# A change to a kernel

A Trainium2 kernel in raw Bass. Each change is traced through the code before it is run; then its result is given, and at the end why.

## The inputs

From the reference program:

~~~python
kernel_name = 'mk_conv_seq_d4_conv_nchw16_r4_045031'
~~~

The reference program's inputs, by name, type and shape:

~~~text
x: float32 [16, 16, 32, 32]
L0_conv_pn_g: float32 [1024]
L0_conv_pn_b: float32 [1024]
L0_conv_Wqk_p: float32 [1024, 2048]
L0_conv_Wv_p: float32 [1024, 1024]
L0_conv_conv_p_w: float32 [128, 1, 3, 3]
L0_conv_conv_p_b: float32 [128]
L0_conv_Wout_p: float32 [1024, 1024]
L0_conv_pln_g: float32 [1024]
L0_conv_pln_b: float32 [1024]
L0_conv_Wqk_w: float32 [1024, 2048]
L0_conv_wn_g: float32 [16384]
L0_conv_wn_b: float32 [16384]
L0_conv_Wv_w: float32 [16384, 1024]
L0_conv_conv_w_w: float32 [128, 1, 3, 3]
L0_conv_conv_w_b: float32 [128]
L0_conv_Wout_w: float32 [1024, 16384]
L1_conv_w1: float32 [16, 16, 3, 3]
L1_conv_b1: float32 [16]
L1_conv_w2: float32 [16, 16, 3, 3]
L1_conv_b2: float32 [16]
L2_conv_w1: float32 [16, 16, 3, 3]
L2_conv_b1: float32 [16]
L2_conv_w2: float32 [16, 16, 3, 3]
L2_conv_b2: float32 [16]
L3_conv_alpha_param: float32 []
L3_conv_beta_param: float32 []
~~~

## The kernel

This version passes the check below. Parts that the changes do not touch are left out, as marked.

~~~python
from contextlib import ExitStack
import concourse.bass as bass
from concourse import mybir
F32 = mybir.dt.float32
ALU = mybir.AluOpType
ACT = mybir.ActivationFunctionType
AX = mybir.AxisListType
P = 128
B, C, S = 16, 16, 32
HEADS = 8
PS = 8
PPW = S // PS
TOK = B * PPW * PPW
PD = PS * PS * C
WD = S * S * C
DH = PD // HEADS
KC = PD // P
TT = TOK // P
NBLK = TT * HEADS
BL = B // TT
G = 4
RG = S // G
WP = S + 2
ROWF = WP * B
ROW = S * B
NSLOT = 4
SLOTF = KC * 1024
HALFF = SLOTF // 2
PREFIX = ["q", "V0", "V1", "V2", "V3", "V4", "k", "V5", "V6", "V7", "v", "wq", "V8", "V9", "wk", "V10", "o",
          "V11", "V12", "V13", "V14", "V15"]
NV = WD // P // KC
NO = WD // 1024
STEPS = 10
NCH = 4
CC = C // NCH
EARLY = 24
SLOTS = STEPS * NCH
LN_EPS, D_EPS, DT = 1e-5, 1e-6, 0.01
LN2 = 0.6931471805599453
NCONV = 4
WS = 2
EDGES = (0, 6, 12, 18, 24, 28, 32)
SLOTS_OF = tuple(e // WS for e in EDGES[1:])
WAVES = len(SLOTS_OF)
NPIECE = 4
QUAD = 32
def columns(w, layer):
    return (0 if w == 0 else EDGES[w] - 1 - layer), (S if w == WAVES - 1 else EDGES[w + 1] - 1 - layer)
CONV_INSIDE = {3: (0, 0), 4: (0, 1), 5: (0, 2), 6: (1, 0), 7: (1, 1), 8: (1, 2), 9: (2, 0), 10: (2, 1), 11: (2, 2),
               12: (3, 0), 13: (3, 2), 14: (4, 1), 15: (4, 3)}
CONV_AHEAD = {14: (4, 0)}
CONV_AFTER = {5: [(0, 3)], 8: [(1, 3)], 11: [(2, 3)], 12: [(3, 1)], 13: [(3, 3)], 14: [(4, 2)],
              15: [(5, layer) for layer in range(NCONV)]}
CONV_ORDER = [c for s_ in range(NO) for c in [d[s_] for d in (CONV_AHEAD, CONV_INSIDE) if s_ in d] + CONV_AFTER.get(s_, [])]
assert CONV_ORDER == [(w, layer) for w in range(WAVES) for layer in range(NCONV)]
def halo_rows(eng, copy, shifts, w, layer, source, waits, halo_sem):
    a_, b_ = columns(w, layer)
    src, halo = source
    at = slice(a_ * B, b_ * B)
    cols = lambda part, g0, g1, dw: src[part, g0:g1, a_ + dw:b_ + dw, :].rearrange("p g w b -> p g (w b)")
    for semaphore, count in waits:
        eng.wait_ge(semaphore, count)
    for dw in shifts:
        copy(halo[dw * QUAD:(dw + 1) * QUAD, 1:G, at], cols(slice(P - QUAD, P), 0, G - 1, dw)).then_inc(halo_sem, 1)
    for n, dw in enumerate(shifts):
        eng.wait_ge(halo_sem, (w * NCONV + layer) * 2 * len(shifts) + n + 1)
        copy(halo[dw * QUAD:dw * QUAD + C, 0:G - 1, at], cols(slice(0, C), 1, G, dw)).then_inc(halo_sem, 1)
def parts(x):
    return [(2, S)] if x < NCH - 1 else [(2, S // 2 + 1), (S // 2 + 1, S)]
def early_columns(half):
    return (EARLY, S) if half else (0, EARLY)
def conv_done(w, layer):
    return w * NCONV // 2 + layer // 2 + 1
PARAMS = [("pn_g", KC), ("pn_b", KC), ("pln_g", KC), ("pln_b", KC), ("wn_g", P), ("wn_b", P),
# ... lines 75 to 79 left out
    _at += _w
NPARAM = _at
UX = ((1, "SV"), (-1, "-SV"))
UY = ((0, "2DV"), (1, "DV"), (-1, "DV"))
UXY = ((2, "DS"), (1, "2DS"), (-1, "-2DS"), (-2, "-DS"))
UYY = ((0, "6DD"), (1, "4DD"), (-1, "4DD"), (2, "DD"), (-2, "DD"))
UXX = ((0, "-2SS"), (2, "SS"), (-2, "SS"))
MATS = ["SV", "-SV", "DV", "2DV", "SS", "-2SS", "DS", "2DS", "-2DS", "-DS", "DD", "4DD", "6DD"]
NF = (S - 2) * B
EDGE_BANK = (3, 4, 0, 1)
MIXED, OUTER, STEP = 2, 3, 7
ONE, MINUS_TWO, ALPHA, BETA = range(2 * len(MATS), 2 * len(MATS) + 4)
NVM = (BETA + 1) * S
TURNS = NCH - 1
SEL = 2 * S - RG
class Slot:
    def __init__(self, k):
        self.k, self.q, self.live = k, k % 2, 1 <= k <= SLOTS
        self.i, self.c = (k - 1) // NCH, (k - 1) % NCH
        self.first = self.i == 0
def build(nc, x_patch, x_window, x_conv, params, wqk_p, wv_p, wout_p, wqk_w, wv_w, wout_w,
          conv_band, conv_halo, vmats, edge, select, image, out):
    with ExitStack() as ctx:
        def sb(name, cols):
            return ctx.enter_context(nc.sbuf_tensor(name, [P, cols], F32))
        def sem(name):
            return ctx.enter_context(nc.semaphore(name))
# ... lines 107 to 119 left out
        bank = ctx.enter_context(nc.psum_tensor("bank", [P, 8, 512], F32))
        def par(name):
            a, b = COL[name]
            return prm[:, a:b]
# ... lines 124 to 140 left out
        at = [0]
        def sm(cols):
            at[0] += cols
            return small[:, at[0] - cols:at[0]]
# ... lines 145 to 153 left out
        dt_ab = sm(2)
        wft = sm(KC * 2 * B)
        ld_patch, ld_prm, ld_win, ld_img = sem("ld_patch"), sem("ld_prm"), sem("ld_win"), sem("ld_img")
        ld_half = [sem(f"ld_half{r}") for r in range(2 * NSLOT)]
        ld_band, ld_vm, ld_edge, ld_sel = sem("ld_band"), sem("ld_vm"), sem("ld_edge"), sem("ld_sel")
        pe = {n: sem("pe_" + n) for n in (
            "slot_used", "patch_mean", "patch_var", "win_mean", "pool", "win_var", "pl_mean", "pl_var", "qkv",
            "scores", "vt", "pt", "attn", "out", "ds", "conv", "fld1", "fld2", "fldxy", "step", "hn", "edge", "chunk")}
        ve = {n: sem("ve_" + n) for n in (
            "order", "consts", "patch_centred", "fl", "pool_sums", "win_sums", "win_centred", "win_sq_sums", "xw", "pl_sums",
            "pl_sq_sums", "pln", "negmax", "prob", "pf", "dsl", "stage", "conv", "bank_turn", "img",
            "clip1", "clipxy", "clip2", "slope", "outer", "khk", "khh", "u", "pad", "scales", "mats", "fin", "halo", "u_in", "band")}
        ac = {n: sem("ac_" + n) for n in (
            "order", "patch_sq", "patch_std", "fl", "win_sq", "win_std", "pl_std", "qkv", "vt", "exp", "pt", "rows",
            "wwk", "wv", "conv", "p2", "sqr", "sqxy", "lnw", "psq", "w15", "ln", "invk", "invh", "low", "high", "x3",
            "halo", "u_in")}
        po = {n: sem("po_" + n) for n in ("zero", "bandz", "padz", "cxy", "m", "num", "cross", "clip_k", "clip_h")}
        st_image, ld_u = sem("st_image"), [sem(f"ld_u{c}") for c in range(NCH)]
        ld_turn = [[sem(f"ld_turn{t}_{c}") for c in range(NCH)] for t in range(1, NCH)]
        ld_last, st_out = [sem(f"ld_last{n}") for n in range(NPIECE)], sem("st_out")
        block = ctx.enter_context(nc.Block())
        CB = (RG + 2) * C
        bands = reg_c[:, 0:3 * NCONV * CB].rearrange("p (m n) -> p m n", n=CB)
        hmats = xw[:, 0:2 * NCONV * P].rearrange("p (m n) -> p m n", n=P)
        NB, NH = 3 * NCONV * 3 * C, NCONV * C
# ... lines 179 to 181 left out
        def halo_source(layer):
            return (xa4, halo_of[0]) if layer % 2 == 0 else (xb4, halo_of[1])
        def halo_waits(w, layer):
            if layer == 0:
                return [(ve["stage"], SLOTS_OF[w]), (po["zero"], 4)]
            before = ve if layer % 2 == 0 else ac
            return [(before["conv"], conv_done(w, layer - 1))]
        la = [0]
        def arena(cols):
            la[0] += cols
            return ring[:, la[0] - cols:la[0]]
        u = [reg_a[:, x * ROWF:(x + 1) * ROWF] for x in range(3)] + [reg_g[:, 0:ROWF]]
        u3 = lambda c: u[c].rearrange("p (w b) -> p w b", b=B)
        x3 = arena(NCH * ROW).rearrange("p (x n) -> p x n", x=NCH)
        edge_m = arena(P)
        dual = lambda cols: [arena(cols) for _ in range(2)]
        vm, sel = arena(NVM), arena(C * SEL)
        turned = arena(TURNS * NCH * ROWF).rearrange("p (t c n) -> p t c n", t=TURNS, c=NCH)
        u_in = lambda c: u[c][:, B:(S + 1) * B]
        u_half = lambda c, half: u[c][:, B + early_columns(half)[0] * B:B + early_columns(half)[1] * B]
        f01, f34, mix = dual(2 * NF), dual(2 * NF), dual(NF)
        p2, cxy, cross, mxy, sqm, num, slope, lnw = (dual(NF) for _ in range(8))
        ab, den, inv_h, kh = dual(2 * NF), dual(2 * NF), dual(NF), dual(2 * NF)
        clip_k, clip_h, low = dual(NF), dual(NF), dual(NF)
        assert la[0] <= NSLOT * SLOTF
        def bank_set(q):
            return 5 - 5 * q
        def pair(q):
            return bank[:, bank_set(q):bank_set(q) + 2, 0:NF]
        def mat(n, quad):
            return vm[quad * QUAD:(quad + 1) * QUAD, n * S:(n + 1) * S]
        def half_ready(eng, k, h):
            eng.wait_ge(ld_half[2 * (k % NSLOT) + h], 16 * (k // NSLOT + 1))
        k1 = len(PREFIX)
        thin_kinds = [kind for kind in PREFIX if kind[0] in "Vw"]
        U_W = 2 * (max(thin_kinds.index("wq"), thin_kinds.index("wk")) + 1)
        U_V = 2 * len(thin_kinds)
        U_ALL = U_V + 2 * NO
        def released(k, h):
            kind = PREFIX[k] if k < k1 else None
            if kind in ("q", "k", "v"):
                return pe["qkv"], 4 * ("q", "k", "v").index(kind) + 2 * (h + 1)
            if kind == "o":
                return pe["out"], 2 * (h + 1)
            return pe["slot_used"], 2 * (thin_kinds.index(kind) if kind else len(thin_kinds) + k - k1) + h + 1
        @block.sync
        def _(sp):
# ... lines 229 to 257 left out
            sp.wait_ge(pe["slot_used"], U_ALL)
            sp.dma_start(vm[:, 0:ALPHA * S], vmats).then_inc(ld_vm, 16)
            sp.dma_start(sel, select).then_inc(ld_sel, 16)
            sp.dma_start(edge_m, edge).then_inc(ld_edge, 16)
# ... lines 262 to 269 left out
            def turn(c):
                for t in range(1, NCH):
                    cut_ = QUAD * t
                    sp.dma_start(turned[cut_:P, t - 1, c, :], u[c][0:P - cut_, :]).then_inc(ld_turn[t - 1][c], 16)
                    sp.dma_start(turned[0:cut_, t - 1, c, :], u[c][P - cut_:P, :]).then_inc(ld_turn[t - 1][c], 16)
# ... lines 275 to 289 left out
        def _(te):
            def all_sum(dst, src, ready, value, signal):
                te.wait_ge(ready, value)
                te.matmul(dst, ones[:, :], src, start=True, stop=True).then_inc(pe[signal], 1)
# ... lines 294 to 324 left out
            def v_slot(s):
                k = PREFIX.index(f"V{s}")
                thin(k, lambda c: xw[:, (s * KC + c) * B:(s * KC + c) * B + 2 * B], 7, 0, s == 0, False)
            def keep_busy(times):
                for _ in range(times):
                    te.matmul(bank[:, 6, :], ones[:, :], prm[:, 0:512], start=True, stop=True)
# ... lines 331 to 346 left out
            def w_slot(kind):
                te.wait_ge(ve["pln"], 1)
                thin(PREFIX.index(kind), lambda c: pln[:, c * 2 * B:(c + 1) * 2 * B], 6, 256 * ("wq", "wk").index(kind), True, True)
# ... lines 350 to 422 left out
            def conv(w, layer):
# ... lines 424 to 437 left out
                for dw in range(3):
                    te.matmul(out_(0, G), bands[:, layer * 3 + dw, C:C + P], src[:, :, a_ + dw:b_ + dw, :],
                              start=(dw == 0), stop=False, skip_group_check=True)
                te.wait_ge(ac["halo"], 2 * (w * NCONV + layer + 1))
                te.wait_ge(ve["halo"], 4 * (w * NCONV + layer + 1))
                te.matmul(out_(0, G - 1), hmats[0:6 * C, layer, :], halo[0:6 * C, 0:G - 1, a_ * B:b_ * B],
                          start=False, stop=True, skip_group_check=True)
                te.matmul(out_(G - 1, G), hmats[0:6 * C, layer + NCONV, :], halo[0:6 * C, G - 1, a_ * B:b_ * B],
                          start=False, stop=True, skip_group_check=True).then_inc(pe["conv"], 1)
            for s_ in range(NO):
                i, m = s_ // NSLOT, s_ % NSLOT
                te.wait_ge(ve["bank_turn"], s_ + 1)
                if s_ == SLOTS_OF[0]:
                    te.wait_ge(ve["band"], 2 * G + 3)
                if s_ in CONV_AHEAD:
                    conv(*CONV_AHEAD[s_])
# ... lines 454 to 466 left out
            def stencil(field, a, t, terms, n):
                off, m = terms[n]
                m = MATS.index(m) + (0 if a.first else len(MATS))
                whole = (u[a.c] if t == 0 else turned[:, t - 1, a.c, :]).rearrange("p (w b) -> p w b", b=B)
                for j in range(NCH):
                    at_ = slice(QUAD * ((j + t) % NCH), QUAD * ((j + t) % NCH + 1))
                    last = te.matmul(bank[QUAD * j:QUAD * (j + 1), field, 0:NF], mat(m, (j + t) % NCH), whole[at_, 2 + off:S + off, :],
                                     start=(n == 0), stop=(n == len(terms) - 1), skip_group_check=True)
                return last
            def add(to, m, from_, start, stop):
                for j in range(NCH):
                    at_ = slice(QUAD * j, QUAD * (j + 1))
                    last = te.matmul(bank[at_, to, 0:NF], mat(m, j), from_[at_, :], start=start, stop=stop, skip_group_check=True)
                return last
            def slot_step(k):
                now, old, older = Slot(k), Slot(k - 1), Slot(k - 2)
                if old.live:
                    te.wait_ge(ld_turn[2][old.c], 32 * (old.i + 1))
                    if old.k > 1:
                        te.wait_ge(ve["clip2"], old.k - 1)
                    stencil(OUTER + 1, old, 3, UYY, 0)
                    stencil(MIXED, old, 2, UXY, 2)
                    if old.k > 1:
                        te.wait_ge(ve["clip2"], old.k - 1)
                    stencil(OUTER, old, 1, UXX, 0)
                    stencil(MIXED, old, 2, UXY, 3).then_inc(pe["fldxy"], 1)
                if older.live:
                    te.wait_ge(ve["outer"], older.k)
                    add(bank_set(older.q) + 1, ONE, ab[older.q][:, 0:NF], True, False)
                if old.live:
                    stencil(OUTER + 1, old, 3, UYY, 1)
                if older.live:
                    add(bank_set(older.q) + 1, ONE, ab[older.q][:, NF:2 * NF], False, False)
                if old.live:
                    stencil(OUTER + 1, old, 3, UYY, 2)
                    stencil(OUTER, old, 1, UXX, 1)
                if older.live:
                    te.wait_ge(po["cross"], older.k)
                    add(bank_set(older.q) + 1, MINUS_TWO, cross[older.q], False, True).then_inc(pe["hn"], 1)
                if old.live:
                    stencil(OUTER + 1, old, 3, UYY, 3)
                if now.live:
                    te.wait_ge(ld_turn[1][now.c], 32 * (now.i + 1))
                    if now.k > 1:
                        te.wait_ge(ve["clipxy"], now.k - 1)
                    stencil(MIXED, now, 2, UXY, 0)
                if old.live:
                    stencil(OUTER, old, 1, UXX, 2)
                    stencil(OUTER + 1, old, 3, UYY, 4).then_inc(pe["fld2"], 1)
                if now.live:
                    stencil(MIXED, now, 2, UXY, 1)
                    te.wait_ge(ld_turn[0][now.c], 32 * (now.i + 1))
                    if now.k > 2:
                        te.wait_ge(ve["khk"], now.k - 2)
                    stencil(bank_set(now.q), now, 1, UY, 0)
                if older.live:
                    te.wait_ge(po["clip_k"], older.k)
                    if older.k > 1:
                        te.wait_ge(ve["u"], older.k - 1)
                    add(STEP, ALPHA, clip_k[older.q], True, False)
                if now.live:
                    if now.k > 2:
                        te.wait_ge(ve["khh"], now.k - 2)
                    elif now.k == 2:
                        te.wait_ge(ac["u_in"], 2)
                    stencil(bank_set(now.q) + 1, now, 2, UX, 0)
                    stencil(bank_set(now.q), now, 1, UY, 1)
                if older.live:
                    te.wait_ge(po["clip_h"], older.k)
                    add(STEP, BETA, clip_h[older.q], False, True).then_inc(pe["step"], 1)
                if now.live:
                    stencil(bank_set(now.q) + 1, now, 2, UX, 1)
                    stencil(bank_set(now.q), now, 1, UY, 2).then_inc(pe["fld1"], 1)
            te.wait_ge(ld_vm, 16)
            te.wait_ge(ve["mats"], 2)
            for k in range(1, SLOTS + 2):
                slot_step(k)
            te.wait_ge(ld_edge, 16)
            for x in range(NCH):
                if x == NCH - 1:
                    slot_step(SLOTS + 2)
                if x < 2:
                    te.wait_ge(ve["clip2"], SLOTS)
                else:
                    te.wait_ge(ve["khk"], SLOTS - 1)
                    te.wait_ge(ve["khh"], SLOTS - 1)
                te.wait_ge(ve["u"], SLOTS - NCH + x + 1)
                for n, (a_, b_) in enumerate(parts(x)):
                    te.matmul(bank[:, EDGE_BANK[x] + n, 0:(b_ - a_) * B], edge_m, u[x][:, a_ * B:b_ * B],
                              start=True, stop=True).then_inc(pe["edge"], 1)
        @block.vector
        def _(v):
            n_order = [0]
            def then(ins):
                n_order[0] += 1
                ins.then_inc(ve["order"], 1)
                v.wait_ge(ve["order"], n_order[0])
            def kb(row, k):
                return row.unsqueeze(1).to_broadcast([P, k, row.shape[1]])
# ... lines 566 to 704 left out
            for n in range(2):
                taps = band_of[n].rearrange("p (m n) -> p m n", n=3 * C)
                for j in range(G):
                    q0, r = j * QUAD, 2 * j + n
                    o = bands[q0:q0 + QUAD, :, r * C:(r + 3) * C]
                    if n:
                        v.wait_ge(ve["band"], j + 1)
                        v.tensor_tensor(o, o, taps[q0:q0 + QUAD], ALU.add).then_inc(ve["band"], 1)
                    else:
                        v.tensor_copy(o, taps[q0:q0 + QUAD]).then_inc(ve["band"], 1)
            v.wait_ge(ac["wv"], 1)
            wv_s, w0, t1, t2 = (reg_b[:, 256 * n:256 * n + 256] for n in range(4))
# ... lines 717 to 725 left out
            v.tensor_tensor(wft, t1, t2, ALU.add).then_inc(ve["bank_turn"], NSLOT)
            v.wait_ge(po["bandz"], 2)
            for o, which in ((hmats[0:6 * C, 0:NCONV, P - C:P], "even"), (hmats[0:6 * C, 0:NCONV, 0:C], "odd"),
                             (hmats[0:6 * C, NCONV:, 0:C], "odd")):
                v.tensor_scalar(o, halo_in, par(which)[0:6 * C], None, ALU.mult).then_inc(ve["band"], 1)
            def conv(w, layer):
                a_, b_ = columns(w, layer)
                v.wait_ge(pe["conv"], w * NCONV + layer + 1)
                xv = xa4[:, :, 1 + a_:1 + b_, :]
                v.scalar_tensor_tensor(
                    xv, bank[:, layer % 2, 0:G * (b_ - a_) * B].rearrange("p (g w b) -> p g w b", g=G, b=B),
                    par("conv_b")[:, layer:layer + 1], xv, ALU.add, ALU.add).then_inc(ve["conv"], 1)
            for n in ("alpha", "beta"):
                then(v.scalar_tensor_tensor(par(n), par(n), -1.0, par(n), ALU.mult, ALU.max))
            v.tensor_scalar(dt_ab, prm[:, COL["alpha"][0]:COL["beta"][1]], DT, None, ALU.mult).then_inc(ve["scales"], 1)
            def halo_and_conv(w, layer):
                halo_rows(v, v.tensor_copy, (1, 2), w, layer, halo_source(layer), halo_waits(w, layer), ve["halo"])
                if layer % 2:
                    conv(w, layer)
            for s_ in range(NO):
# ... lines 746 to 749 left out
                v.wait_ge(pe["slot_used"], U_V + 2 * (s_ + 1))
                tr = reg_b[:, 1024 + 256 * m:1024 + 256 * (m + 1)]
                v.transpose(tr, bank[:, 4 + m, 0:256]).then_inc(ve["bank_turn"], 1)
                v.wait_ge(ve["bank_turn"], s_ + NSLOT + 1)
                xv = xa4[:, :, 1 + WS * s_:1 + WS * (s_ + 1), :]
                got = tr.rearrange("p (g w b) -> p g w b", g=G, b=2 * B)[:, :, :, 0:B]
                v.tensor_tensor(xv, xv, got, ALU.add).then_inc(ve["stage"], 1)
                for w, layer in CONV_AFTER.get(s_, ()):
                    halo_and_conv(w, layer)
            def slot_step(k):
                now, old, older = Slot(k), Slot(k - 1), Slot(k - 2)
                two = lambda a_: a_.rearrange("p (x n) -> p x n", x=2)
                if old.live:
                    v.wait_ge(ac["p2"], old.k)
                    v.wait_ge(ac["sqr"], old.k)
                    v.scalar_tensor_tensor(slope[old.q], pair(old.q)[:, 1, :], 1.0, p2[old.q], ALU.add, ALU.add).then_inc(ve["slope"], 1)
                    v.wait_ge(pe["fld2"], old.k)
                    v.tensor_scalar(two(f34[old.q]), bank[:, OUTER:OUTER + 2, 0:NF], 10.0, -10.0, ALU.min, ALU.max).then_inc(ve["clip2"], 1)
                    v.wait_ge(ve["clip2"], old.k)
                    v.scalar_tensor_tensor(two(ab[old.q]), pair(old.q), 1.0, two(f34[old.q]), ALU.add, ALU.mult).then_inc(ve["outer"], 1)
                if now.live:
                    v.wait_ge(pe["fld1"], now.k)
                    v.tensor_scalar(two(f01[now.q]), pair(now.q), 10.0, -10.0, ALU.min, ALU.max).then_inc(ve["clip1"], 1)
                    v.wait_ge(pe["fldxy"], now.k)
                    v.tensor_scalar(mix[now.q], bank[:, MIXED, 0:NF], 10.0, -10.0, ALU.min, ALU.max).then_inc(ve["clipxy"], 1)
                if older.live:
                    v.wait_ge(ac["high"], older.k)
                    if older.first:
                        v.wait_ge(ac["x3"], older.k)
                    inner = u[older.c][:, 2 * B:S * B]
                    v.scalar_tensor_tensor(inner, bank[:, STEP, 0:NF], DT, inner, ALU.subtract, ALU.add).then_inc(ve["u"], 1)
                if old.live:
                    v.wait_ge(po["num"], old.k)
                    v.wait_ge(ac["invk"], old.k)
                    v.tensor_tensor(kh[old.q][:, 0:NF], num[old.q], pair(old.q)[:, 0, :], ALU.mult).then_inc(ve["khk"], 1)
                if older.live:
                    if older.k <= SLOTS - NCH:
                        v.wait_ge(ve["u"], older.k)
                        image_ = u3(older.c)
                        v.tensor_copy(image_[:, 1:S + 1:S - 1, :], image_[:, 2:S:S - 3, :]).then_inc(ve["pad"], 1)
                if old.live:
                    v.wait_ge(pe["hn"], old.k)
                    v.wait_ge(ac["invh"], old.k)
                    v.tensor_tensor(kh[old.q][:, NF:2 * NF], pair(old.q)[:, 1, :], inv_h[old.q], ALU.mult).then_inc(ve["khh"], 1)
            v.wait_ge(ld_vm, 16)
            for n, m in enumerate((ALPHA, BETA)):
                v.tensor_scalar(vm[:, m * S:(m + 1) * S], vm[:, ONE * S:(ONE + 1) * S], dt_ab[:, n:n + 1], None, ALU.mult).then_inc(ve["mats"], 1)
            v.wait_ge(po["padz"], 2)
            for x in range(1, NCH, 2):
                v.wait_ge(pe["chunk"], x + 1)
                v.tensor_copy(u_half(x, 1), bank[:, 4 + x, 0:(S - EARLY) * B]).then_inc(ve["u_in"], 1)
            v.wait_ge(ve["scales"], 1)
            def finish(x):
                v.wait_ge(ac["x3"], x + 1)
                x3c = x3[:, x, :].rearrange("p (w b) -> p w b", b=B)
                for n, (a_, b_) in enumerate(parts(x)):
                    v.wait_ge(pe["edge"], x + n + 1)
                    got = bank[:, EDGE_BANK[x] + n, 0:(b_ - a_) * B].rearrange("p (w b) -> p w b", b=B)
                    inner = x3c[:, a_ - 1:b_ - 1, :]
                    v.scalar_tensor_tensor(inner, got, 0.7, inner, ALU.mult, ALU.add).then_inc(ve["fin"], 1)
                    w0, w1 = (0 if a_ == 2 else S - 1), (S if b_ == S else 1)
                    step, from_ = max(w1 - w0 - 1, 1), (b_ - a_ - 1 if a_ > 2 else 0)
                    rim = x3c[:, w0:w1:step, :]
                    v.scalar_tensor_tensor(rim, got[:, from_::max(b_ - a_ - 1, 1), :] if w1 - w0 > 1 else got[:, from_:from_ + 1, :], 0.7,
                                           rim, ALU.mult, ALU.add).then_inc(ve["fin"], 1)
            for k in range(1, SLOTS + 2):
                slot_step(k)
            for x in range(NCH - 1):
                finish(x)
            slot_step(SLOTS + 2)
            finish(NCH - 1)
        @block.scalar
        def _(a):
            a.dma_start(prm[:, :], params).then_inc(ld_prm, 16)
            nc.scalar.preload_act_table_set("sqrt_and_others")
            a.wait_ge(ve["consts"], 1)
            for h in range(2):
                at_h = slice(h * KC * TOK // 2, (h + 1) * KC * TOK // 2)
                a.wait_ge(ve["patch_centred"], h + 1)
                a.activation(reg_b[:, at_h], reg_a[:, at_h], ACT.Square).then_inc(ac["patch_sq"], 1)
            a.wait_ge(pe["patch_var"], 1)
            a.activation(rstd_p, bank[:, 1, 0:TOK], ACT.Sqrt, bias=eps_ln, scale=1.0 / PD).then_inc(ac["patch_std"], 1)
            a.wait_ge(ld_prm, 16)
            for c in range(KC):
                a.wait_ge(ve["fl"], c + 1)
                a.activation(fl[:, c, :], fl[:, c, :], ACT.Identity, bias=par("pn_b")[:, c:c + 1]).then_inc(ac["fl"], 1)
            a.wait_ge(ve["win_centred"], 1)
            a.activation(reg_g[:, :], xw[:, 0:P * B], ACT.Square).then_inc(ac["win_sq"], 1)
            for n in range(4):
                if n == 1:
                    a.wait_ge(pe["pl_var"], 1)
                    a.activation(pl_rstd, bank[:, 1, 0:B], ACT.Sqrt, bias=eps_ln, scale=1.0 / PD).then_inc(ac["pl_std"], 1)
                if n == 2:
                    a.wait_ge(pe["win_var"], 1)
                    a.activation(wrstd, bank[:, 2, 0:B], ACT.Sqrt, bias=eps_ln, scale=1.0 / WD).then_inc(ac["win_std"], 1)
                a.wait_ge(pe["qkv"], n + 1)
                a.activation(reg_c[:, n * 512:(n + 1) * 512], bank[:, 4 + n % 2, :], ACT.Copy).then_inc(ac["qkv"], 1)
            a.wait_ge(po["zero"], 1)
            a.dma_start(xa4[:, :, 1:S + 1, :], x_conv.rearrange("p (g w b) -> p g w b", g=G, b=B)).then_inc(ld_img, 16)
            for n in range(4):
# ... lines 850 to 878 left out
            for w, layer in CONV_ORDER:
                a_, b_ = columns(w, layer)
                halo_rows(a, lambda o, i: a.activation(o, i, ACT.Copy), (0,), w, layer, halo_source(layer),
                          halo_waits(w, layer), ac["halo"])
                if layer % 2:
                    continue
                a.wait_ge(pe["conv"], w * NCONV + layer + 1)
                a.activation(xb4[:, :, 1 + a_:1 + b_, :],
                             bank[:, layer % 2, 0:G * (b_ - a_) * B].rearrange("p (g w b) -> p g w b", g=G, b=B),
                             ACT.Relu, bias=par("conv_b")[:, layer:layer + 1]).then_inc(ac["conv"], 1)
            def slot_step(k):
                now, old, older = Slot(k), Slot(k - 1), Slot(k - 2)
                if old.live:
                    a.wait_ge(ve["clip1"], old.k)
                    a.activation(pair(old.q), f01[old.q].rearrange("p (x n) -> p x n", x=2), ACT.Square).then_inc(ac["sqr"], 1)
                    a.wait_ge(ve["clipxy"], old.k)
                    a.activation(sqm[old.q], mix[old.q], ACT.Square).then_inc(ac["sqxy"], 1)
                    a.wait_ge(ve["slope"], old.k)
                    a.activation(lnw[old.q], slope[old.q], ACT.Ln, bias=D_EPS).then_inc(ac["lnw"], 1)
                    a.wait_ge(ve["slope"], old.k)
                    a.activation(den[old.q][:, 0:NF], slope[old.q], ACT.Square).then_inc(ac["psq"], 1)
                    a.wait_ge(ac["lnw"], old.k)
                    a.activation(den[old.q][:, NF:2 * NF], lnw[old.q], ACT.Exp, bias=LN2, scale=1.5).then_inc(ac["w15"], 1)
                if older.live:
                    a.wait_ge(pe["step"], older.k)
                    a.activation(low[older.q], bank[:, STEP, 0:NF], ACT.Relu, bias=DT, scale=-1.0).then_inc(ac["low"], 1)
                if old.live:
                    a.wait_ge(ac["psq"], old.k)
                    a.wait_ge(ac["w15"], old.k)
                    a.activation(den[old.q], den[old.q], ACT.Ln, bias=D_EPS).then_inc(ac["ln"], 1)
                if older.live:
                    a.wait_ge(ac["low"], older.k)
                    a.activation(bank[:, STEP, 0:NF], low[older.q], ACT.Relu, bias=2 * DT, scale=-1.0).then_inc(ac["high"], 1)
                if now.live:
                    a.wait_ge(ve["clip1"], now.k)
                    a.activation(p2[now.q], f01[now.q][:, 0:NF], ACT.Square).then_inc(ac["p2"], 1)
                if old.live:
                    a.wait_ge(ve["outer"], old.k)
                    a.wait_ge(ac["ln"], old.k)
                    a.activation(pair(old.q)[:, 0, :], den[old.q][:, 0:NF], ACT.Exp, scale=-1.0).then_inc(ac["invk"], 1)
                    a.wait_ge(ac["ln"], old.k)
                    a.activation(inv_h[old.q], den[old.q][:, NF:2 * NF], ACT.Exp, scale=-1.0).then_inc(ac["invh"], 1)
            a.wait_ge(po["padz"], 2)
            for x in range(0, NCH, 2):
                a.wait_ge(pe["chunk"], x + 1)
                a.activation(u_half(x, 1), bank[:, 4 + x, 0:(S - EARLY) * B], ACT.Copy).then_inc(ac["u_in"], 1)
            for x in range(NCH):
                a.wait_ge(ld_u[x], 16)
                a.wait_ge((ve if x % 2 else ac)["u_in"], x // 2 + 1)
                a.activation(x3[:, x, :], u_in(x), ACT.Copy, scale=0.3).then_inc(ac["x3"], 1)
            for k in range(1, SLOTS + 3):
                slot_step(k)
        @block.gpsimd
        def _(p):
            p.memset(xa[:, :], 0.0).then_inc(po["zero"], 1)
            p.wait_ge(pe["scores"], 4)
            p.memset(reg_d[:, :], 0.0).then_inc(po["zero"], 1)
            p.wait_ge(ve["img"], TT)
            p.memset(bands, 0.0).then_inc(po["bandz"], 1)
            p.wait_ge(po["bandz"], 1)
            p.dma_start(band_in, conv_band).then_inc(ld_band, 16)
            p.dma_start(reg_g[0:6 * C, NB:NB + NH], conv_halo).then_inc(ld_band, 16)
            p.wait_ge(pe["slot_used"], U_V)
            p.memset(hmats, 0.0).then_inc(po["bandz"], 1)
            p.memset(reg_e[:, :], 0.0).then_inc(po["zero"], 1)
            p.wait_ge(ve["pf"], 4)
            p.memset(reg_f[:, :], 0.0).then_inc(po["zero"], 1)
            p.memset(reg_a[:, :], 0.0).then_inc(po["padz"], 1)
            p.wait_ge(ve["band"], 2 * G + 3)
            p.memset(reg_g[:, :], 0.0).then_inc(po["padz"], 1)
            def slot_step(k):
                now, old = Slot(k), Slot(k - 1)
                if old.live:
                    p.wait_ge(ve["clipxy"], old.k)
                    p.wait_ge(po["cxy"], old.k)
                    p.tensor_tensor(cross[old.q], cxy[old.q], mix[old.q], ALU.mult).then_inc(po["cross"], 1)
                    p.wait_ge(ve["clip2"], old.k)
                    p.tensor_tensor(mxy[old.q], f34[old.q][:, 0:NF], f34[old.q][:, NF:2 * NF], ALU.mult).then_inc(po["m"], 1)
                    p.wait_ge(ac["sqxy"], old.k)
                    p.wait_ge(po["m"], old.k)
                    p.tensor_tensor(num[old.q], mxy[old.q], sqm[old.q], ALU.subtract).then_inc(po["num"], 1)
                if now.live:
                    p.wait_ge(ve["clip1"], now.k)
                    p.tensor_tensor(cxy[now.q], f01[now.q][:, 0:NF], f01[now.q][:, NF:2 * NF], ALU.mult).then_inc(po["cxy"], 1)
                if old.live:
                    p.wait_ge(ve["khk"], old.k)
                    p.tensor_scalar(clip_k[old.q], kh[old.q][:, 0:NF], 5.0, -5.0, ALU.min, ALU.max).then_inc(po["clip_k"], 1)
                    p.wait_ge(ve["khh"], old.k)
                    p.tensor_scalar(clip_h[old.q], kh[old.q][:, NF:2 * NF], 5.0, -5.0, ALU.min, ALU.max).then_inc(po["clip_h"], 1)
            for k in range(1, SLOTS + 2):
                slot_step(k)
    return nc
def vertical_operators(np):
    sv = np.eye(S) * 2 + np.eye(S, k=1) + np.eye(S, k=-1)
    dv = np.eye(S, k=1) - np.eye(S, k=-1)
    edge = np.eye(S)
    edge[0], edge[S - 1] = edge[1], edge[S - 2]
    ops = {"SV": sv / 8, "DV": dv / 8, "SS": sv @ sv / 64, "DS": dv @ sv / 64, "DD": dv @ dv / 64}
    def op(name):
        factor = name[:-2]
        return {"": 1, "-": -1}.get(factor) or int(factor), ops[name[-2:]]
    mats = [(op(n)[0] * op(n)[1]).T for n in MATS] + [(op(n)[0] * op(n)[1] @ edge).T for n in MATS] + [np.eye(S), -2 * np.eye(S)]
    return (np.tile(np.concatenate(mats, 1), (NCH, 1)).astype(np.float32), np.kron(np.eye(CC), edge.T).astype(np.float32))
def kernel(**inputs):
# ... lines 983 to 1003 left out
    d["conv_band"] = np.tile(conv_w[:, :, :, ::-1, :].transpose(2, 0, 4, 3, 1).reshape(C, 3 * NCONV * 3 * C), (RG, 1))
# ... lines 1005 to 1008 left out
    cols = {
# ... lines 1010 to 1015 left out
        "conv_b": np.tile(conv_b.T, (RG, 1)),
# ... lines 1017 to 1029 left out
    for n in ("x_patch", "x_window", "x_conv", "params", "wqk_p", "wv_p", "wout_p", "wqk_w", "wv_w", "wout_w",
# ... lines 1031 to 1033 left out
        args.append(nc.dram_tensor(n, arrays[n].shape, F32, kind="ExternalInput").ap())
    args.append(nc.dram_tensor("image", (C * S, EARLY * B), F32).ap())
    args.append(nc.dram_tensor("out", (NCH * P, ROW), F32, kind="ExternalOutput").ap())
# ... lines 1037 to 1041 left out
~~~

## The check

Each version is built for the chip and then run in the instruction-level simulator with its race detector on. The run must end, and the outputs must be finite and agree with the reference within bounds. A version can fail by a data race, a semaphore race, a deadlock, NaN or inf, wrong values, a read of memory that it has not written, or a refusal by the build. The simulator fills memory that was never written with NaN and refuses most reads of bytes that still belong to an earlier tile.

## Change 1, to the kernel above

~~~diff
--- before.py
+++ after.py
@@ -86,7 +86,7 @@
 UXX = ((0, "-2SS"), (2, "SS"), (-2, "SS"))
 MATS = ["SV", "-SV", "DV", "2DV", "SS", "-2SS", "DS", "2DS", "-2DS", "-DS", "DD", "4DD", "6DD"]
 NF = (S - 2) * B
-EDGE_BANK = (3, 4, 0, 1)
+EDGE_BANK = (2, 0, 1, 3)
 MIXED, OUTER, STEP = 2, 3, 7
 ONE, MINUS_TWO, ALPHA, BETA = range(2 * len(MATS), 2 * len(MATS) + 4)
 NVM = (BETA + 1) * S
@@ -162,7 +162,7 @@
         ve = {n: sem("ve_" + n) for n in (
             "order", "consts", "patch_centred", "fl", "pool_sums", "win_sums", "win_centred", "win_sq_sums", "xw", "pl_sums",
             "pl_sq_sums", "pln", "negmax", "prob", "pf", "dsl", "stage", "conv", "bank_turn", "img",
-            "clip1", "clipxy", "clip2", "slope", "outer", "khk", "khh", "u", "pad", "scales", "mats", "fin", "halo", "u_in", "band")}
+            "clip1", "clipxy", "clip2", "slope", "outer", "khk", "khh", "u", "pad", "scales", "mats", "fin", "shift", "halo", "u_in", "band")}
         ac = {n: sem("ac_" + n) for n in (
             "order", "patch_sq", "patch_std", "fl", "win_sq", "win_std", "pl_std", "qkv", "vt", "exp", "pt", "rows",
             "wwk", "wv", "conv", "p2", "sqr", "sqxy", "lnw", "psq", "w15", "ln", "invk", "invh", "low", "high", "x3",
@@ -204,6 +204,7 @@
         ab, den, inv_h, kh = dual(2 * NF), dual(2 * NF), dual(NF), dual(2 * NF)
         clip_k, clip_h, low = dual(NF), dual(NF), dual(NF)
         assert la[0] <= NSLOT * SLOTF
+        halves = (slice(0, NF // 2), slice(NF // 2, NF))
         def bank_set(q):
             return 5 - 5 * q
         def pair(q):
@@ -473,11 +474,14 @@
                     last = te.matmul(bank[QUAD * j:QUAD * (j + 1), field, 0:NF], mat(m, (j + t) % NCH), whole[at_, 2 + off:S + off, :],
                                      start=(n == 0), stop=(n == len(terms) - 1), skip_group_check=True)
                 return last
-            def add(to, m, from_, start, stop):
+            def add(to, m, from_, start, stop, cols=slice(0, NF)):
                 for j in range(NCH):
                     at_ = slice(QUAD * j, QUAD * (j + 1))
-                    last = te.matmul(bank[at_, to, 0:NF], mat(m, j), from_[at_, :], start=start, stop=stop, skip_group_check=True)
+                    last = te.matmul(bank[at_, to, cols], mat(m, j), from_[at_, cols], start=start, stop=stop, skip_group_check=True)
                 return last
+            def edge_of(x):
+                te.wait_ge(ve["u"], SLOTS - NCH + x + 1)
+                te.matmul(bank[:, EDGE_BANK[x], 0:NF], edge_m, u[x][:, 2 * B:S * B], start=True, stop=True).then_inc(pe["edge"], 1)
             def slot_step(k):
                 now, old, older = Slot(k), Slot(k - 1), Slot(k - 2)
                 if old.live:
@@ -519,6 +523,10 @@
                     if now.k > 2:
                         te.wait_ge(ve["khk"], now.k - 2)
                     stencil(bank_set(now.q), now, 1, UY, 0)
+                if old.k == SLOTS:
+                    te.wait_ge(ld_edge, 16)
+                    te.wait_ge(ve["clipxy"], SLOTS)
+                    edge_of(0)
                 if older.live:
                     te.wait_ge(po["clip_k"], older.k)
                     if older.k > 1:
@@ -541,19 +549,32 @@
             te.wait_ge(ve["mats"], 2)
             for k in range(1, SLOTS + 2):
                 slot_step(k)
-            te.wait_ge(ld_edge, 16)
-            for x in range(NCH):
-                if x == NCH - 1:
-                    slot_step(SLOTS + 2)
-                if x < 2:
-                    te.wait_ge(ve["clip2"], SLOTS)
-                else:
-                    te.wait_ge(ve["khk"], SLOTS - 1)
-                    te.wait_ge(ve["khh"], SLOTS - 1)
-                te.wait_ge(ve["u"], SLOTS - NCH + x + 1)
-                for n, (a_, b_) in enumerate(parts(x)):
-                    te.matmul(bank[:, EDGE_BANK[x] + n, 0:(b_ - a_) * B], edge_m, u[x][:, a_ * B:b_ * B],
-                              start=True, stop=True).then_inc(pe["edge"], 1)
+            last = Slot(SLOTS)
+            te.wait_ge(ve["khk"], SLOTS - 1)
+            edge_of(1)
+            te.wait_ge(ve["clip2"], SLOTS)
+            for n, cols in enumerate(halves):
+                te.matmul(bank[:, EDGE_BANK[last.c] + n, 0:NF // 2], edge_m, u[last.c][:, 2 * B:S * B][:, cols],
+                          start=True, stop=False, skip_group_check=True)
+            te.wait_ge(ve["outer"], SLOTS)
+            for n, cols in enumerate(halves):
+                add(bank_set(last.q) + 1, ONE, ab[last.q][:, 0:NF], True, False, cols)
+                add(bank_set(last.q) + 1, ONE, ab[last.q][:, NF:2 * NF], False, False, cols)
+                if n == 0:
+                    te.wait_ge(po["cross"], SLOTS)
+                add(bank_set(last.q) + 1, MINUS_TWO, cross[last.q], False, True, cols).then_inc(pe["hn"], 1)
+            te.wait_ge(po["clip_k"], SLOTS)
+            te.wait_ge(ve["u"], SLOTS - 1)
+            for n, cols in enumerate(halves):
+                add(STEP, ALPHA, clip_k[last.q], True, False, cols)
+                te.wait_ge(po["clip_h"], SLOTS + n)
+                add(STEP, BETA, clip_h[last.q], False, True, cols).then_inc(pe["step"], 1)
+            te.wait_ge(ve["khh"], SLOTS - 1)
+            edge_of(2)
+            for n, cols in enumerate(halves):
+                te.wait_ge(ac["high"], SLOTS + n)
+                te.matmul(bank[:, EDGE_BANK[last.c] + n, 0:NF // 2], edge_m, slope[last.q][:, cols],
+                          start=False, stop=True, skip_group_check=True).then_inc(pe["edge"], 1)
         @block.vector
         def _(v):
             n_order = [0]
@@ -756,49 +777,6 @@
                 v.tensor_tensor(xv, xv, got, ALU.add).then_inc(ve["stage"], 1)
                 for w, layer in CONV_AFTER.get(s_, ()):
                     halo_and_conv(w, layer)
-            def slot_step(k):
-                now, old, older = Slot(k), Slot(k - 1), Slot(k - 2)
-                two = lambda a_: a_.rearrange("p (x n) -> p x n", x=2)
-                if old.live:
-                    v.wait_ge(ac["p2"], old.k)
-                    v.wait_ge(ac["sqr"], old.k)
-                    v.scalar_tensor_tensor(slope[old.q], pair(old.q)[:, 1, :], 1.0, p2[old.q], ALU.add, ALU.add).then_inc(ve["slope"], 1)
-                    v.wait_ge(pe["fld2"], old.k)
-                    v.tensor_scalar(two(f34[old.q]), bank[:, OUTER:OUTER + 2, 0:NF], 10.0, -10.0, ALU.min, ALU.max).then_inc(ve["clip2"], 1)
-                    v.wait_ge(ve["clip2"], old.k)
-                    v.scalar_tensor_tensor(two(ab[old.q]), pair(old.q), 1.0, two(f34[old.q]), ALU.add, ALU.mult).then_inc(ve["outer"], 1)
-                if now.live:
-                    v.wait_ge(pe["fld1"], now.k)
-                    v.tensor_scalar(two(f01[now.q]), pair(now.q), 10.0, -10.0, ALU.min, ALU.max).then_inc(ve["clip1"], 1)
-                    v.wait_ge(pe["fldxy"], now.k)
-                    v.tensor_scalar(mix[now.q], bank[:, MIXED, 0:NF], 10.0, -10.0, ALU.min, ALU.max).then_inc(ve["clipxy"], 1)
-                if older.live:
-                    v.wait_ge(ac["high"], older.k)
-                    if older.first:
-                        v.wait_ge(ac["x3"], older.k)
-                    inner = u[older.c][:, 2 * B:S * B]
-                    v.scalar_tensor_tensor(inner, bank[:, STEP, 0:NF], DT, inner, ALU.subtract, ALU.add).then_inc(ve["u"], 1)
-                if old.live:
-                    v.wait_ge(po["num"], old.k)
-                    v.wait_ge(ac["invk"], old.k)
-                    v.tensor_tensor(kh[old.q][:, 0:NF], num[old.q], pair(old.q)[:, 0, :], ALU.mult).then_inc(ve["khk"], 1)
-                if older.live:
-                    if older.k <= SLOTS - NCH:
-                        v.wait_ge(ve["u"], older.k)
-                        image_ = u3(older.c)
-                        v.tensor_copy(image_[:, 1:S + 1:S - 1, :], image_[:, 2:S:S - 3, :]).then_inc(ve["pad"], 1)
-                if old.live:
-                    v.wait_ge(pe["hn"], old.k)
-                    v.wait_ge(ac["invh"], old.k)
-                    v.tensor_tensor(kh[old.q][:, NF:2 * NF], pair(old.q)[:, 1, :], inv_h[old.q], ALU.mult).then_inc(ve["khh"], 1)
-            v.wait_ge(ld_vm, 16)
-            for n, m in enumerate((ALPHA, BETA)):
-                v.tensor_scalar(vm[:, m * S:(m + 1) * S], vm[:, ONE * S:(ONE + 1) * S], dt_ab[:, n:n + 1], None, ALU.mult).then_inc(ve["mats"], 1)
-            v.wait_ge(po["padz"], 2)
-            for x in range(1, NCH, 2):
-                v.wait_ge(pe["chunk"], x + 1)
-                v.tensor_copy(u_half(x, 1), bank[:, 4 + x, 0:(S - EARLY) * B]).then_inc(ve["u_in"], 1)
-            v.wait_ge(ve["scales"], 1)
             def finish(x):
                 v.wait_ge(ac["x3"], x + 1)
                 x3c = x3[:, x, :].rearrange("p (w b) -> p w b", b=B)
@@ -812,11 +790,63 @@
                     rim = x3c[:, w0:w1:step, :]
                     v.scalar_tensor_tensor(rim, got[:, from_::max(b_ - a_ - 1, 1), :] if w1 - w0 > 1 else got[:, from_:from_ + 1, :], 0.7,
                                            rim, ALU.mult, ALU.add).then_inc(ve["fin"], 1)
+            def slot_step(k):
+                now, old, older = Slot(k), Slot(k - 1), Slot(k - 2)
+                two = lambda a_: a_.rearrange("p (x n) -> p x n", x=2)
+                if old.live:
+                    v.wait_ge(ac["p2"], old.k)
+                    v.wait_ge(ac["sqr"], old.k)
+                    v.scalar_tensor_tensor(slope[old.q], pair(old.q)[:, 1, :], 1.0, p2[old.q], ALU.add, ALU.add).then_inc(ve["slope"], 1)
+                    v.wait_ge(pe["fld2"], old.k)
+                    v.tensor_scalar(two(f34[old.q]), bank[:, OUTER:OUTER + 2, 0:NF], 10.0, -10.0, ALU.min, ALU.max).then_inc(ve["clip2"], 1)
+                    v.wait_ge(ve["clip2"], old.k)
+                    v.scalar_tensor_tensor(two(ab[old.q]), pair(old.q), 1.0, two(f34[old.q]), ALU.add, ALU.mult).then_inc(ve["outer"], 1)
+                    if old.k == SLOTS:
+                        finish(0)
+                if now.live:
+                    v.wait_ge(pe["fld1"], now.k)
+                    v.tensor_scalar(two(f01[now.q]), pair(now.q), 10.0, -10.0, ALU.min, ALU.max).then_inc(ve["clip1"], 1)
+                    v.wait_ge(pe["fldxy"], now.k)
+                    v.tensor_scalar(mix[now.q], bank[:, MIXED, 0:NF], 10.0, -10.0, ALU.min, ALU.max).then_inc(ve["clipxy"], 1)
+                if older.live:
+                    v.wait_ge(ac["high"], older.k)
+                    if older.first:
+                        v.wait_ge(ac["x3"], older.k)
+                    inner = u[older.c][:, 2 * B:S * B]
+                    v.scalar_tensor_tensor(inner, bank[:, STEP, 0:NF], DT, inner, ALU.subtract, ALU.add).then_inc(ve["u"], 1)
+                if old.live:
+                    v.wait_ge(po["num"], old.k)
+                    v.wait_ge(ac["invk"], old.k)
+                    v.tensor_tensor(kh[old.q][:, 0:NF], num[old.q], pair(old.q)[:, 0, :], ALU.mult).then_inc(ve["khk"], 1)
+                if older.live:
+                    if older.k <= SLOTS - NCH:
+                        v.wait_ge(ve["u"], older.k)
+                        image_ = u3(older.c)
+                        v.tensor_copy(image_[:, 1:S + 1:S - 1, :], image_[:, 2:S:S - 3, :]).then_inc(ve["pad"], 1)
+                if old.live and old.k < SLOTS:
+                    v.wait_ge(pe["hn"], old.k)
+                    v.wait_ge(ac["invh"], old.k)
+                    v.tensor_tensor(kh[old.q][:, NF:2 * NF], pair(old.q)[:, 1, :], inv_h[old.q], ALU.mult).then_inc(ve["khh"], 1)
+                elif old.live:
+                    v.wait_ge(ac["invh"], SLOTS)
+                    for n, cols in enumerate(halves):
+                        v.wait_ge(pe["hn"], SLOTS + n)
+                        v.tensor_tensor(kh[old.q][:, NF:2 * NF][:, cols], pair(old.q)[:, 1, cols], inv_h[old.q][:, cols], ALU.mult).then_inc(ve["khh"], 1)
+                        if n == 0:
+                            finish(1)
+            v.wait_ge(ld_vm, 16)
+            for n, m in enumerate((ALPHA, BETA)):
+                v.tensor_scalar(vm[:, m * S:(m + 1) * S], vm[:, ONE * S:(ONE + 1) * S], dt_ab[:, n:n + 1], None, ALU.mult).then_inc(ve["mats"], 1)
+            v.wait_ge(po["padz"], 2)
+            for x in range(1, NCH, 2):
+                v.wait_ge(pe["chunk"], x + 1)
+                v.tensor_copy(u_half(x, 1), bank[:, 4 + x, 0:(S - EARLY) * B]).then_inc(ve["u_in"], 1)
+            v.wait_ge(ve["scales"], 1)
             for k in range(1, SLOTS + 2):
                 slot_step(k)
-            for x in range(NCH - 1):
-                finish(x)
-            slot_step(SLOTS + 2)
+            v.tensor_scalar(x3[:, NCH - 1, :], x3[:, NCH - 1, :], -0.7 * DT, None, ALU.add).then_inc(ve["shift"], 1)
+            finish(2)
+            v.wait_ge(ve["shift"], 1)
             finish(NCH - 1)
         @block.scalar
         def _(a):
@@ -926,8 +956,14 @@
                 a.wait_ge(ld_u[x], 16)
                 a.wait_ge((ve if x % 2 else ac)["u_in"], x // 2 + 1)
                 a.activation(x3[:, x, :], u_in(x), ACT.Copy, scale=0.3).then_inc(ac["x3"], 1)
-            for k in range(1, SLOTS + 3):
+            for k in range(1, SLOTS + 2):
                 slot_step(k)
+            last = Slot(SLOTS)
+            for n, cols in enumerate(halves):
+                a.wait_ge(pe["step"], SLOTS + n)
+                a.activation(low[last.q][:, cols], bank[:, STEP, cols], ACT.Relu, bias=DT, scale=-1.0).then_inc(ac["low"], 1)
+                a.wait_ge(ac["low"], SLOTS + n)
+                a.activation(slope[last.q][:, cols], low[last.q][:, cols], ACT.Relu, bias=2 * DT, scale=-1.0).then_inc(ac["high"], 1)
         @block.gpsimd
         def _(p):
             p.memset(xa[:, :], 0.0).then_inc(po["zero"], 1)
@@ -963,8 +999,13 @@
                 if old.live:
                     p.wait_ge(ve["khk"], old.k)
                     p.tensor_scalar(clip_k[old.q], kh[old.q][:, 0:NF], 5.0, -5.0, ALU.min, ALU.max).then_inc(po["clip_k"], 1)
-                    p.wait_ge(ve["khh"], old.k)
-                    p.tensor_scalar(clip_h[old.q], kh[old.q][:, NF:2 * NF], 5.0, -5.0, ALU.min, ALU.max).then_inc(po["clip_h"], 1)
+                    if old.k < SLOTS:
+                        p.wait_ge(ve["khh"], old.k)
+                        p.tensor_scalar(clip_h[old.q], kh[old.q][:, NF:2 * NF], 5.0, -5.0, ALU.min, ALU.max).then_inc(po["clip_h"], 1)
+                    else:
+                        for n, cols in enumerate(halves):
+                            p.wait_ge(ve["khh"], SLOTS + n)
+                            p.tensor_scalar(clip_h[old.q][:, cols], kh[old.q][:, NF:2 * NF][:, cols], 5.0, -5.0, ALU.min, ALU.max).then_inc(po["clip_h"], 1)
             for k in range(1, SLOTS + 2):
                 slot_step(k)
     return nc
~~~

### Trace

1. Hunks in order.
- `EDGE_BANK` becomes (2, 0, 1, 3): x=0 in bank 2, x=1 in bank 0, x=2 in bank 1, x=3 halves in banks 3 and 4.
- New semaphore `ve["shift"]`.
- `halves` = columns 0:240 and 240:480 (NF = 30·16 = 480).
- `add` takes `cols`; new `edge_of(x)` writes `bank[:, EDGE_BANK[x], 0:NF]` and increments `pe["edge"]`.
- PE `slot_step(41)` calls `edge_of(0)`.
- The PE tail replaces `slot_step(42)`: banks 6 and 7 by halves, banks 3 and 4 accumulate u[3] and then `slope`.
- Vector: `finish` moved up, `finish(0)` and `finish(1)` inside `slot_step(41)`, `khh` for slot 40 in two halves.
- Vector tail: shift of `x3[:, 3, :]`, `finish(2)`, `finish(3)`; no update of u for slot 40.
- Scalar: the loop ends at 41; the tail reads `bank[:, STEP, cols]` and writes `low[0]` and `slope[0]` by halves.
- GpSimd: `clip_h` for slot 40 in two halves.

2. Numbers. SLOTS = 40. Slot 40 has q = 0, c = 3, so `bank_set` = 5 and its pair is banks 5 and 6. Slot 39 has q = 1, banks 0 and 1. MIXED is bank 2, OUTER banks 3 and 4, STEP bank 7. `ve["u"]` now ends at 39.

3. Is bank 2 free for `edge_of(0)`? Its last reader is the `mix` clip of slot 40, closed by `te.wait_ge(ve["clipxy"], SLOTS)`. That clip sits in vector `slot_step(40)` and needs `pe["fldxy"]` 40, raised at the top of PE `slot_step(41)`, ahead of this wait. `ve["u"]` ≥ 37 is the last update of chunk 0 (slot 37). `finish(0)` waits `pe["edge"]` ≥ 1. The PE waits ahead of `edge_of(0)` in step 41 are `clip2` 39, `outer` 39, `cross` 39, all raised before vector step 41, so no cycle forms through `finish(0)`.

4. `edge_of(1)` into bank 0. Bank 0 is last read by `kh[1][:, 0:NF] = num·pair[:, 0]` of slot 39; `te.wait_ge(ve["khk"], SLOTS - 1)` covers it, and that instruction itself waited `ac["invk"]` 39. `ve["u"]` ≥ 38 holds the chunk 1 update. Edge count 2 matches `finish(1)`'s `x + n + 1`.

5. Banks 3 and 4, first matmuls with u[3]. `ve["clip2"]` ≥ 40 follows the last vector read of those banks. u[3] was last written at slot 36, covered by the earlier wait on `ve["u"]` 38. Each half has its own bank with `start=True`, so neither clears the other's written bits. Widths: `parts(3)` gives (2,17) and (17,32), 15·16 = 240 columns each, equal to NF // 2.

6. Bank 6 by halves. PE tail, n = 0: three `add` calls into `bank[at_, 6, 0:240]`, the last with `.then_inc(pe["hn"], 1)`, count 40. Then n = 1 starts with no wait at all: `add(bank_set(last.q) + 1, ONE, ab[last.q][:, 0:NF], True, False, cols)` writes `bank[at_, 6, 240:480]` on all four quadrants, through twelve matmuls, count 41.
Vector, n = 0: `v.wait_ge(pe["hn"], SLOTS + n)` passes at 40, then `tensor_tensor` reads `pair(old.q)[:, 1, 0:240]`, which is bank 6, all 128 partitions.
Does anything order that read against the n = 1 writes? The read waits on `ac["invh"]` 40 and `pe["hn"]` 40. `ac["invh"]` 40 follows `ve["outer"]` 40 and scalar work, none of which depends on `hn` 41. Earlier vector waits in step 41 (among them `pe["edge"]` 1, `ac["high"]` 39, `po["num"]` 40, `ac["invk"]` 40) come from PE instructions issued before the tail's bank 6 writes, from the vector engine's own earlier instructions, or from other engines that never wait on `hn`. In the other direction, PE has no wait on `ve["khh"]` 40 between the halves. So the two accesses are unordered.

7. Do disjoint columns excuse it? The Trainium skill, page "PSUM — Partial Sum Buffer", states that two engines on the same bank and quadrant collide whether they touch the same bytes or disjoint columns, and that guards must go by bank and quadrant, not by address. PE writes quadrants 0 to 3 of bank 6 while VectorE reads all four. This is a PSUM bank conflict. The `start=True` of half 1 clears only bits, so half 0's data would survive; the fault is the missing order, not the values.

8. Bank 7 by halves. PE n = 0: ALPHA and BETA into `bank[at_, 7, 0:240]`, `pe["step"]` 40. PE n = 1 issues `add(STEP, ALPHA, clip_k[last.q], True, False, cols)` at once, then BETA after `po["clip_h"]` 41. Scalar n = 0 waits `pe["step"]` 40 and reads `bank[:, STEP, 0:240]`. PE waits on `ac["high"]` 40 only after `edge_of(2)`, past both halves. `po["clip_h"]` 41 derives from `ve["khh"]` 41, which has no link to `ac["low"]` 40. A second conflict of the same kind, TensorE write against ScalarE read. Entry to bank 7 itself is closed by `te.wait_ge(ve["u"], SLOTS - 1)`.

9. Entry to bank 6. Prior readers are the slope and `ab` instructions of vector step 41; `te.wait_ge(ve["outer"], SLOTS)` follows the second, and the scalar Square into the pair is ordered ahead through `ac["sqr"]` 40.

10. `edge_of(2)` into bank 1: `ve["khh"]` ≥ 39 follows the last read of bank 1, `ve["u"]` ≥ 39 is reachable. Edge counts run 3, then 4 and 5 for the halves, as `finish(2)` and `finish(3)` expect. `finish(3)` n = 0 reads bank 3 while PE writes bank 4, a different bank.

11. Cycles in the tail. `finish(1)` needs edge 2, issued before `hn` 40. `khh` 40 and 41 lead to `clip_h` 40 and 41, `step` 40 and 41, `low` and `high` 40 and 41, edge 4 and 5. `finish(2)` needs edge 3, which follows `step` 41; that needs only vector work placed before it. Every wait is reachable.

12. Reuse of `slope[0]`. Its readers for slot 40 are Ln and Square on ScalarE; scalar step 41 waits `ac["psq"]` and `ac["lnw"]` 40 before the tail overwrites it. PE reads each half after `ac["high"]` 40 + n.

13. Values for chunk 3. Before: u += high − DT, then x3 += 0.7·edge·u. Now the bank holds edge·u + edge·high, and each row of `edge` holds a single 1, so the missing term is −0.7·DT on every element, rims included. The shift supplies it, ordered by `v.wait_ge(ve["shift"], 1)`; x3[3] was awaited at `ac["x3"]` 4 in vector step 6. The sync engine's output waits on `ve["fin"]` are left out; the count and order of those increments are unchanged.

14. Weighing. Counts, banks 0 to 4 and arithmetic close. Two unordered accesses to one PSUM bank remain, both missing an order on every schedule. First met is bank 6: the VectorE read of columns 0:240 after `hn` 40 against the TensorE writes of columns 240:480. Bank 7 follows. The one way through is a detector that compares bytes only. The forecast is a data race by PSUM bank conflict.

Verdict before the run: it fails with a data race (chance of passing: 12 in 100).

### Result

The version failed with a data race.

~~~text
PsumBankConflict: PSUM bank conflict (core 0): DVE READ(bank) and the earlier PE WRITE(bank) both use PSUM bank 6, partitions 0-31, and nothing orders them: the earlier instruction is PE instruction #5080 and engine DVE is only synchronized with PE instructions through #5071.
Prior Instruction I-6137 :  PE Matmult out=[dt.float32@bank_set+3312:[[4096, 32], [1, 240]]] in=[dt.float32@ring_set+17520:[[32768, 32], [1, 240]], dt.float32@ring_set+3040:[[32768, 32], [1, 32]]] start_tensor_calc=False stop_tensor_calc=True tile_size=(32, 32) tile_position=(0, 0) 
Current Instruction I-7503 : DVE TensorTensor wait:S[pe_hn]>=40 out=[dt.float32@ring_set+28320:[[32768, 128], [1, 240]]] in=[dt.float32@bank_set+3072:[[4096, 128], [1, 240]], dt.float32@ring_set+26880:[[32768, 128], [1, 240]]] op=AluOpType.mult  update:S[ve_khh]++1
~~~

## Trying a fix

Step 6 found it: I-6137 (#5080) writes bank 6 from 3312 = 3072 + 240, nine matmuls past #5071, where `pe["hn"]` is 40; I-7503 reads at 3072. Step 8's bank 7 repeats it. Second halves need separate, already drained banks, preserving the overlap: 2 and 5.

~~~diff
--- before.py
+++ after.py
@@ -206,4 +206,5 @@
         assert la[0] <= NSLOT * SLOTF
         halves = (slice(0, NF // 2), slice(NF // 2, NF))
+        hn_banks, step_banks = (6, MIXED), (STEP, 5)
         def bank_set(q):
             return 5 - 5 * q
@@ -559,15 +560,17 @@
             te.wait_ge(ve["outer"], SLOTS)
             for n, cols in enumerate(halves):
-                add(bank_set(last.q) + 1, ONE, ab[last.q][:, 0:NF], True, False, cols)
-                add(bank_set(last.q) + 1, ONE, ab[last.q][:, NF:2 * NF], False, False, cols)
+                if n == 1:
+                    te.wait_ge(ve["fin"], 2)
+                add(hn_banks[n], ONE, ab[last.q][:, 0:NF], True, False, cols)
+                add(hn_banks[n], ONE, ab[last.q][:, NF:2 * NF], False, False, cols)
                 if n == 0:
                     te.wait_ge(po["cross"], SLOTS)
-                add(bank_set(last.q) + 1, MINUS_TWO, cross[last.q], False, True, cols).then_inc(pe["hn"], 1)
+                add(hn_banks[n], MINUS_TWO, cross[last.q], False, True, cols).then_inc(pe["hn"], 1)
             te.wait_ge(po["clip_k"], SLOTS)
             te.wait_ge(ve["u"], SLOTS - 1)
             for n, cols in enumerate(halves):
-                add(STEP, ALPHA, clip_k[last.q], True, False, cols)
+                add(step_banks[n], ALPHA, clip_k[last.q], True, False, cols)
                 te.wait_ge(po["clip_h"], SLOTS + n)
-                add(STEP, BETA, clip_h[last.q], False, True, cols).then_inc(pe["step"], 1)
+                add(step_banks[n], BETA, clip_h[last.q], False, True, cols).then_inc(pe["step"], 1)
             te.wait_ge(ve["khh"], SLOTS - 1)
             edge_of(2)
@@ -832,5 +835,5 @@
                     for n, cols in enumerate(halves):
                         v.wait_ge(pe["hn"], SLOTS + n)
-                        v.tensor_tensor(kh[old.q][:, NF:2 * NF][:, cols], pair(old.q)[:, 1, cols], inv_h[old.q][:, cols], ALU.mult).then_inc(ve["khh"], 1)
+                        v.tensor_tensor(kh[old.q][:, NF:2 * NF][:, cols], bank[:, hn_banks[n], cols], inv_h[old.q][:, cols], ALU.mult).then_inc(ve["khh"], 1)
                         if n == 0:
                             finish(1)
@@ -962,5 +965,5 @@
             for n, cols in enumerate(halves):
                 a.wait_ge(pe["step"], SLOTS + n)
-                a.activation(low[last.q][:, cols], bank[:, STEP, cols], ACT.Relu, bias=DT, scale=-1.0).then_inc(ac["low"], 1)
+                a.activation(low[last.q][:, cols], bank[:, step_banks[n], cols], ACT.Relu, bias=DT, scale=-1.0).then_inc(ac["low"], 1)
                 a.wait_ge(ac["low"], SLOTS + n)
                 a.activation(slope[last.q][:, cols], low[last.q][:, cols], ACT.Relu, bias=2 * DT, scale=-1.0).then_inc(ac["high"], 1)
~~~

The halves no longer share a bank. `ve["fin"]` 2 follows both reads of bank 2 in `finish(0)`, which needs only edge 1, issued earlier, so no cycle arises. `po["clip_k"]` 40 follows `ve["khk"]` 40, the last read of bank 5. Column ranges and counts stay as they were. The remaining risk is a second fault hidden behind the first, perhaps in the left-out output waits; passing is likely. Chance of passing: 85 in 100.

The patched version passed the check.

The run confirms that separate banks for the second halves close both conflicts in the simulator; the patched version was not run on a chip. It cures the fault and keeps the halves. Bank 2 was not already drained, as the try put it: `finish(0)` still has to read the result of `edge_of(0)` there, so the second `hn` half waits for `ve["fin"]` 2. The forecast's "needs only edge 1" is too narrow: `finish(0)` also waits `ac["x3"]` 1, which needs nothing from the tail. The remark on output waits guessed at left-out lines.

## Why change 1 failed

The rule, from the Trainium skill's "PSUM — Partial Sum Buffer": two engines on one bank and quadrant must be ordered, even on disjoint columns. Before the change, each slot raised `hn` and `step` once, after all of its `add` matmuls into that bank. By that page, where the accesses overlap in time a chip raises `PSUM_COLLISION` (status 1004) and the read mostly returns wrong data.

The trace in hindsight. Steps 6 and 7 decided it and hold. The run settles step 14's doubt: a detector that compared only bytes would have let two disjoint column ranges pass, and this one reports by bank and partitions. Step 8's bank 7 conflict was never reached by a run; the patched version moves that half as well. Step 3's list of waits omits `ld_edge` at 16, raised by a printed load, and `ld_turn[2]` at 320, whose increments depend on sync lines left out. Step 13 left the output waits open, and said so; the patched version keeps the shift and the `fin` order and passed.

To carry over. When a matmul result is split into column halves so that a reader can start on the first, check which PSUM bank each half uses. If they share a bank and quadrant, the early read needs an order against the later half's writes, although the columns are disjoint.
